# A change to a kernel

A Trainium2 kernel in raw Bass. Each change is traced through the code before it is run; then its result is given, and at the end why.

## The inputs

The reference program's inputs, by name, type and shape:

~~~text
L0_attn_x: float32 [8, 256, 256]
L0_attn_Wq: float32 [256, 256]
L0_attn_bq: float32 [256]
L0_attn_Wk: float32 [64, 256]
L0_attn_bk: float32 [64]
L0_attn_Wv: float32 [64, 256]
L0_attn_bv: float32 [64]
L0_attn_Wo: float32 [256, 256]
L0_attn_bo: float32 [256]
L0_attn_q_gain: float32 [16]
L0_ffn_router_w: float32 [8, 256]
L0_ffn_gate_w: float32 [8, 512, 256]
L0_ffn_up_w: float32 [8, 512, 256]
L0_ffn_down_w: float32 [8, 256, 512]
~~~

## The kernel

This version passes the check below. Parts that the changes do not touch are left out, as marked.

~~~python
from contextlib import ExitStack
import concourse.bass as bass
from concourse import mybir
F32, F16, BF16 = mybir.dt.float32, mybir.dt.float16, mybir.dt.bfloat16
I32 = mybir.dt.int32
ALU, ACT, AX = mybir.AluOpType, mybir.ActivationFunctionType, mybir.AxisListType
P = 128
B, S, D = 8, 256, 256
H, KVH = 16, 4
HD = D // H
E, I = 8, 512
TOP_P = 0.9
LN_EPS = 1e-5
RMS_EPS = 1.1920929e-07
NT = B * S // P
BT = 4
BLK = BT * P
KD = D // P
KI = I // P
QKVW = D + 2 * KVH * HD
QK = H + KVH
G = H // KVH
W3 = KD * I
VW = 3 * HD + 1
XS = 1024.0
WTOP = 14
TANH_C = 0.5 * 2.0 ** -WTOP / XS
H_C = 2.0 ** (-3 - 1 - 2 * WTOP - 20)
CF_C = 0.5 * 2.0 ** (3 - WTOP)
MASKED = -64.0
RANGES = {"fp": (0, 31), "wp": (3, 7), "ff": (4, 35), "ap": (8, 23), "qk": (9, 24), "a3": (10, 25), "hd": (12, 27),
          "pw": (13, 28), "os": (14, 29), "op": (15, 30), "st": (24, 35)}
CUTS = sorted({n for a, b in RANGES.values() for n in (a, b + 1) if n >= 4} | {5, 7})
RUNS = list(zip(CUTS, CUTS[1:]))
def active(n):
    return {f for f, (a, b) in RANGES.items() if a <= n <= b}
class Lane:
    def __init__(self, sem, stage, labels, extra=0):
        self.sem, self.labels = sem, labels
        self.first = RANGES[stage][0]
        self.per = len(labels)
        self.credit = self.per + extra
    def inc(self, instr, label):
        assert label in self.labels
        instr.then_inc(self.sem, 1)
    def value(self, n, label):
        return self.per * (n - self.first + 1) + self.labels.index(label) + 1
    def wait(self, eng, n, label):
        eng.wait_ge(self.sem, self.value(n, label))
BANK_USES = [
# ... lines 51 to 64 left out
USE = {"qk": 0, "op.tp": 1, "pw": 2, "sc0": 3, "fp.tp": 4, "pt0": 6, "a3": 7, "op.mm": 8, "pv0": 9, "sc1": 10,
       "fp.lg": 11, "pt1": 12}
def build(nc, d):
    with ExitStack() as ctx:
        def sb(name, shape, dt):
            return ctx.enter_context(nc.sbuf_tensor(name, shape, dt))
        def sem(name):
            return ctx.enter_context(nc.semaphore(name))
        X = sb("X", [P, NT, D], F32)
        W = sb("W", [P, E, 2, 3, W3], F16)
        room = sb("room", [P, 3 * W3], F32)
        stage = room[:, :].rearrange("p (j w) -> p j w", j=3)
        NP3 = 3 * G * P
        P32 = room[:, 0:NP3].rearrange("p (b g k) -> p b g k", b=3, g=G)
        PH, PL = (room[:, NP3 + j * NP3 // 2:NP3 + (j + 1) * NP3 // 2].bitcast(F16).rearrange(
            "p (b g k) -> p b g k", b=3, g=G) for j in range(2))
        XS16 = sb("XS16", [P, 2, 2, KD, BT, P], F16)
        HS = sb("HS", [P, 2, 2, KI, BLK], F16)
        TS = sb("TS", [P, 2, BLK], F32)
        H32 = sb("H32", [P, 2, BLK], F32)
        WT = sb("WT", [P, NT // BT, BT, E], F32)
        WTC = sb("WTC", [P, 2, BT], F32)
        MXW = sb("MXW", [P, 3], F32)
        MAW = sb("MAW", [P, 3], F32)
        PEW = sb("PEW", [P, 3], F32)
        SCW = sb("SCW", [P, 3], F32)
        GUD = sb("GUD", [P, 1], F32)
        TSC = sb("TSC", [P, E, 1], F32)
        CF = sb("CF", [P, E, 1], F32)
        RW = sb("RW", [P, KD, E], F32)
        WQKV = sb("WQKV", [P, KD, QKVW], F32)
        WO = sb("WO", [P, KD, D], F32)
        BQKV = sb("BQKV", [P, QKVW], F32)
        BO = sb("BO", [P, D], F32)
        GN = sb("GN", [P, H], F32)
        AG = sb("AG", [P, KVH, G], F32)
        SGN = sb("SGN", [P, H], F32)
        COS = sb("COS", [P, 2, HD // 2], F32)
        SIN = sb("SIN", [P, 2, HD // 2], F32)
        NSIN = sb("NSIN", [P, 2, HD // 2], F32)
        ident = sb("ident", [P, P], F32)
        ident16 = sb("ident16", [P, P], F16)
        MB = sb("MB", [P, G, P], F16)
        LOW = sb("LOW", [P, E, E], F32)
        MH = sb("MH", [P, QK], F32)
        LN = {k: (sb(f"ST{k}", [P, 6], F32), sb(f"MV{k}", [P, 2], F32), sb(f"VE{k}", [P, 1], F32),
                  sb(f"RS{k}", [P, 1], F32), sb(f"XN{k}", [P, D], F32), sb(f"XT{k}", [P, KD, P], F32))
              for k in ("f", "a")}
        NM = sb("NM", [P, 1], F32)
        EX = sb("EX", [P, E], F32)
        ES = sb("ES", [P, 1], F32)
        EC = sb("EC", [P, 1], F32)
        PR = sb("PR", [P, E], F32)
        EQ = sb("EQ", [P, E, E], F32)
        GT = sb("GT", [P, E, E], F32)
        CUM = sb("CUM", [P, E], F32)
        QKV = sb("QKV", [P, QKVW], F32)
        SQ = sb("SQ", [P, QK * HD], F32)
        SS = sb("SS", [P, QK], F32)
        MS = sb("MS", [P, QK], F32)
        RR = sb("RR", [P, QK], F32)
        QN = sb("QN", [P, QK * HD], F32)
        RA = sb("RA", [P, QK * HD], F32)
        RB = sb("RB", [P, QK, 2, HD // 2], F32)
        QS = sb("QS", [P, H, 4, HD], F16)
        KS = sb("KS", [P, KVH, 2, 4, HD], F16)
        VR = sb("VR", [P, 2, KVH, HD], F32)
        VS = sb("VS", [P, 3, 2, KVH, VW], BF16)
        QT = sb("QT", [P, 2, 2, H // 2, P], F16)
        KT = sb("KT", [P, 2, KVH, 2, 2, P], F16)
        MX = sb("MX", [P, 2, G], F32)
        NB = sb("NB", [P, 2, G], F32)
        RC = sb("RC", [P, 2 * G], F32)
        RD = sb("RD", [P, 2 * G, HD], F32)
        OB = sb("OB", [P, 2, 2, KVH, G * HD], F32)
        OS = sb("OS", [P, D], F32)
        OT = sb("OT", [P, KD, P], F32)
        GB = [ctx.enter_context(nc.psum_tensor(f"G{i}", [P, BLK], F32)) for i in range(2)]
        UB = [ctx.enter_context(nc.psum_tensor(f"U{i}", [P, BLK], F32)) for i in range(2)]
        YB = ctx.enter_context(nc.psum_tensor("YB", [P, BLK], F32))
        BA, BB, BC = (ctx.enter_context(nc.psum_tensor(f"B{c}", [P, BLK], F32)) for c in "ABC")
# ... lines 146 to 152 left out
        items = range(2)
        L = {}
        for name, stage_, labels in [
# ... lines 156 to 158 left out
            ("p_ap", "ap", ["tp"]), ("p_qk", "qk", ["qkv"]), ("p_a3", "a3", ["qt", "kt"]),
            ("p_hd", "hd", ["sa0", "sb0", "pt0.0", "pt0.1", "pt0.2", "pv0", "sa1", "sb1", "pt1.0", "pt1.1", "pt1.2"]),
            ("p_pw", "pw", ["pv"]), ("p_op", "op", ["tp", "mm"]),
            ("a_ff", "ff", [f"{s}{i}" for i in range(8) for s in ("tanh", "hi")]),
            ("a_xt", "fp", ["xt"]), ("a_rt", "fp", ["ex"]),
            ("a_wp", "wp", [f"hi{x}.{j}" for x in items for j in range(3)]),
            ("a_ap", "ap", ["xt"]), ("a_a3", "a3", ["qhi", "khi0", "khi1", "qe"]),
            ("a_hd", "hd", [f"{s}{x}.{i}" for x in items for s, c in (("e", 8), ("h", 3)) for i in range(c)]),
            ("a_op", "op", ["ot"]),
            ("v_ff", "ff", [f"{s}{i}" for i in range(8) for s in ("t", "h")]),
            ("v_y", "ff", [f"y{i}" for i in range(8)]), ("v_wc", "ff", ["wc0", "wc1"]),
            ("v_ln", "fp", ["stats", "aggr", "eps", "xn"]), ("v_sp", "fp", ["xh", "xl"]),
            ("v_rt", "fp", ["mx", "rc", "p", "eq", "gt", "cum", "wt"]),
            ("v_wp", "wp", [f"{s}{x}" for x in items for s in ("mx.0.", "mx.1.", "mx.2.", "cl", "pe", "rc", "sc", "tsc", "gu", "cf", "lo.0.", "lo.1.", "lo.2.")]),
            ("v_al", "ap", ["stats", "aggr", "eps", "xn"]),
            ("v_qk", "qk", ["qb", "ss", "ms"]),
            ("v_a3", "a3", ["qn", "rb0", "rb1", "r", "qlo", "klo0", "klo1", "ke0", "ke1"]),
            ("v_hd", "hd", ["mx0.0", "mx0.1", "nb0.0", "mx0.2", "nb0.1", "l0.0", "l0.1", "l0.2", "rc0", "rd0", "ob0",
                            "mx1.0", "mx1.1", "nb1.0", "mx1.2", "nb1.1", "l1.0", "l1.1", "l1.2"]),
            ("v_pw", "pw", ["rc", "rd", "ob"]), ("v_op", "op", ["ad"]),
            ("g_ff", "ff", [f"lo{i}" for i in range(8)]),
            ("g_ln", "fp", ["rs"]), ("g_rt", "fp", ["eq", "b", "bp"]), ("g_wp", "wp", ["ar0", "ar1"]),
            ("g_al", "ap", ["rs", "bo"]), ("g_qk", "qk", ["sq", "rr", "sg", "v1", "r1", "v2", "r2", "v3"]), ("g_a3", "a3", ["ra"]),
            ("g_os", "os", ["os"]),
            ("g_hd", "hd", ["k0.0", "k0.1", "k1.0", "k1.1"]),
        ]:
            extra = {"p_y": 4, "v_y": 4, "a_wp": 3, "v_wp": 13, "g_wp": 1}.get(name, 0)
            L[name] = Lane(sem(name), stage_, labels, extra)
        def give_credit(eng, prefix):
            for name, lane in L.items():
                if name.startswith(prefix):
                    eng.sem_inc(lane.sem, lane.credit)
        def wait_apart(lane, eng, n, label):
            lane.wait(eng, n, label)
            if not isinstance(n, int):
                eng.sem_inc(s_apart, 1)
        def steps(eng, body):
            for a, b in RUNS:
                if b - a == 1:
                    body(a, active(a))
                else:
                    with eng.Fori(a, b) as n:
                        body(n, active(a))
        def blk(n):
            return ((n - 4) // BT) % (NT // BT)
        def xpar(n):
            return (n // BT + 1) % 2
        def bank_ready(eng, n, act, use, banks="ABC"):
# ... lines 207 to 226 left out
        def pe_gu(eng, n, act, i):
            h, m = divmod(i, 4)
            e = (n % 4) * 2 + h
            if i == 0:
                L["v_sp"].wait(eng, n - 1 if "fp" in act else 31, "xl")
            if i % 4 == 0 and "wp" in act:
                L["a_wp"].wait(eng, n if h else n - 1, f"hi{1 - h}.2")
                L["v_wp"].wait(eng, n if h else n - 1, f"lo.2.{1 - h}")
            if i < 2:
                L["v_ff"].wait(eng, n - 1, f"h{i + 6}")
            else:
                L["v_ff"].wait(eng, n, f"h{i - 2}")
# ... lines 239 to 247 left out
        def pe_y(eng, n, i):
# ... lines 249 to 253 left out
            elif i == 4:
                L["a_ff"].wait(eng, n, "hi3")
            L["v_y"].wait(eng, n - 1 if i == 0 else n, f"y{(i - 1) % 8}")
            if isinstance(n, int) and n == 4:
                L["a_rt"].wait(eng, 3, "ex")
# ... lines 259 to 269 left out
        def pe_tp(eng, lane, ready, n, k_, bank, c):
            L[ready].wait(eng, n, "xn")
            for k in range(KD):
                mm = eng.transpose(bank[:, c + k * P:c + (k + 1) * P], LN[k_][4][:, k * P:(k + 1) * P], ident[:, :])
            L[lane].inc(mm, "tp")
        def pe_lg(eng, n, bank):
            L["a_xt"].wait(eng, n, "xt")
            for k in range(KD):
                mm = eng.matmul(bank[:, 0:E], LN["f"][5][:, k, :], RW[:, k, :], start=(k == 0), stop=(k == KD - 1))
            L["p_lg"].inc(mm, "lg")
        def pe_qkv(eng, n, act):
            bank_ready(eng, n, act, "qk")
            L["a_ap"].wait(eng, n - 1, "xt")
            for k in range(KD):
                mm = eng.matmul(BA[:, 0:QKVW], LN["a"][5][:, k, :], WQKV[:, k, :], start=(k == 0), stop=(k == KD - 1))
            L["p_qk"].inc(mm, "qkv")
# ... lines 286 to 318 left out
        def pe_pt(eng, n, act, it):
            for b, bank in enumerate((BA, BB, BC)):
                if b == 0:
                    L["g_hd"].wait(eng, n, f"k{it}.0")
                elif b == 1:
                    L["a_hd"].wait(eng, n, f"e{it}.7")
                else:
                    L["g_hd"].wait(eng, n, f"k{it}.1")
                bank_ready(eng, n, act, f"pt{it}", "ABC"[b])
                for g in range(G):
                    mm = eng.transpose(bank[:, g * P:(g + 1) * P], P32[:, b, g, :], ident[:, :])
                L["p_hd"].inc(mm, f"pt{it}.{b}")
# ... lines 331 to 345 left out
        def pe_op_tp(eng, n, act):
            bank_ready(eng, n, act, "op.tp")
            L["g_os"].wait(eng, n - 1, "os")
            for k in range(KD):
                mm = eng.transpose(BB[:, k * P:(k + 1) * P], OS[:, k * P:(k + 1) * P], ident[:, :])
            L["p_op"].inc(mm, "tp")
        def pe_op_mm(eng, n, act):
            if "a3" not in act:
                bank_ready(eng, n, act, "op.mm")
            L["a_op"].wait(eng, n, "ot")
            for k in range(KD):
                mm = eng.matmul(BB[:, D:2 * D], OT[:, k, :], WO[:, k, :], start=(k == 0), stop=(k == KD - 1))
            L["p_op"].inc(mm, "mm")
# ... lines 359 to 393 left out
        def act_tanh(eng, n, i):
            e = (n % 4) * 2 + i // 4
            L["p_gu"].wait(eng, n, f"gu{i}")
            wait_apart(L["v_ff"], eng, n - 1 if i < 2 else n, f"h{(i - 2) % 8}")
            L["a_ff"].inc(eng.activation(TS[:, i % 2, :], GB[i % 2][:, :], ACT.Tanh, scale=TSC[:, e, :]), f"tanh{i}")
        def act_hi(eng, n, i):
            h, m = divmod(i, 4)
            L["v_ff"].wait(eng, n, f"h{i}")
            if m == 0:
                L["p_y"].wait(eng, n if h else n - 1, "y3" if h else "y7")
            L["a_ff"].inc(eng.activation(HS[:, h, 0, m, :], H32[:, i % 2, :], ACT.Copy), f"hi{i}")
        def act_xt(eng, n, bank=None, both=False):
            L["p_fp"].wait(eng, n, "tp")
            if both:
                L["p_ap"].wait(eng, n, "tp")
            L["v_sp"].wait(eng, n - 1, "xl")
            L["p_lg"].wait(eng, n - 1, "lg")
            L["a_xt"].inc(eng.activation(LN["f"][5][:, :, :].rearrange("p a b -> p (a b)"),
                                         (BA if bank is None else bank)[:, 0:D], ACT.Copy), "xt")
        def act_rt(eng, n, bank):
            L["p_lg"].wait(eng, n, "lg")
            L["v_rt"].wait(eng, n, "mx")
            L["a_rt"].inc(eng.activation(EX[:, :], bank[:, 0:E], ACT.Exp, bias=NM[:, 0:1], accum_out=ES[:, 0:1]), "ex")
        def act_wp(eng, n, x, js):
            e = 2 * (n - 4) + 1 + x
            wait_apart(L["v_wp"], eng, n, f"sc{x}")
            for j in js:
                L["a_wp"].inc(eng.activation(W[:, e, 0, j, :], stage[:, j, :], ACT.Copy, scale=SCW[:, j:j + 1]), f"hi{x}.{j}")
        def act_exps(eng, n, it, qt, heads):
            kv = 2 * (n % 2) + it
            L["v_hd"].wait(eng, n, f"nb{it}.{qt}")
            wait_apart(L["p_hd"], eng, n if it else n - 1, "pt0.2" if it else "pt1.2")
            for g in heads:
                if qt == 0:
                    s, p = BA[:, g * P:(g + 1) * P], P32[:, 0, g, :]
                else:
                    s = (BB, BC)[g // 2][:, (g % 2) * 2 * P:(g % 2 + 1) * 2 * P].rearrange("p (a b) -> p a b", a=2)
                    p = P32[:, 1:3, g, :]
                L["a_hd"].inc(eng.activation(p, s, ACT.Exp, bias=NB[:, qt, g:g + 1], scale=AG[:, kv, g:g + 1]),
                              f"e{it}.{qt * G + g}")
        def act_ph(eng, n, it):
            L["p_hd" if it else "p_pw"].wait(eng, n, "pv0" if it else "pv")
            for b, bank in enumerate((BA, BB, BC)):
                L["p_hd"].wait(eng, n, f"pt{it}.{b}")
                L["a_hd"].inc(eng.activation(PH[:, b, :, :].rearrange("p a b -> p (a b)"), bank[:, :], ACT.Copy), f"h{it}.{b}")
        def act_ap_xt(eng, n):
            L["p_ap"].wait(eng, n, "tp")
            L["p_qk"].wait(eng, n, "qkv") if not isinstance(n, int) or n > 8 else None
            L["a_ap"].inc(eng.activation(LN["a"][5][:, :, :].rearrange("p a b -> p (a b)"), BA[:, D:2 * D], ACT.Copy), "xt")
        def act_a3_hi(eng, n):
            L["v_a3"].wait(eng, n, "r")
            L["p_a3"].wait(eng, n - 1, "kt")
            q = RA[:, 0:H * HD].rearrange("p (h c) -> p h c", c=HD)
            k = RA[:, H * HD:].rearrange("p (h c) -> p h c", c=HD)
            L["a_a3"].inc(eng.activation(QS[:, :, 0:4:2, :], q.unsqueeze(2).broadcast_to([P, H, 2, HD]), ACT.Copy), "qhi")
            for s in range(2):
                L["a_a3"].inc(eng.activation(KS[:, :, :, s, :], k.unsqueeze(2).broadcast_to([P, KVH, 2, HD]), ACT.Copy), f"khi{s}")
        def act_qe(eng, n):
            wait_apart(L["p_a3"], eng, n, "qt")
            L["a_a3"].inc(eng.activation(QT[:, ((n - 10) // 2) % 2, n % 2, :, :].rearrange("p a b -> p (a b)"),
                                         BA[:, :].bitcast(F16), ACT.Copy), "qe")
        def act_ot(eng, n):
            L["p_op"].wait(eng, n, "tp")
            L["p_op"].wait(eng, n - 1, "mm")
            L["a_op"].inc(eng.activation(OT[:, :, :].rearrange("p a b -> p (a b)"), BB[:, 0:D], ACT.Copy), "ot")
        def act_body(eng, n, act):
            first = isinstance(n, int) and n == 4
            last = isinstance(n, int) and n == 7
            for p in range(16):
# ... lines 463 to 473 left out
                if p == 2 and "a3" in act:
                    act_a3_hi(eng, n)
                if p in (4, 12) and "wp" in act and not (last and p == 12):
                    act_wp(eng, n, p // 8, (0, 1))
                if p in (4, 12) and "hd" in act:
                    act_exps(eng, n, p // 8, 1, (0, 1))
                if p == 5 and "fp" in act:
                    act_xt(eng, n, both="ap" in act)
                if p == 5 and "ap" in act:
                    act_ap_xt(eng, n)
                if p in (5, 13) and "wp" in act and not (last and p == 13):
                    act_wp(eng, n, p // 8, (2,))
                if p in (7, 15) and "hd" in act:
                    act_ph(eng, n, p // 8)
                if p == 9 and "a3" in act:
# ... lines 489 to 493 left out
        def dve_t(eng, n, i):
            L["a_ff"].wait(eng, n, f"tanh{i}")
            L["v_ff"].inc(eng.scalar_tensor_tensor(TS[:, i % 2, :], TS[:, i % 2, :], 1.0, GB[i % 2][:, :],
                                                   ALU.add, ALU.mult), f"t{i}")
        def dve_h(eng, n, i):
            L["v_ff"].wait(eng, n, f"t{i}")
            m, j = (n, i - 2) if i >= 2 else (n - 1, i + 6)
            L["a_ff"].wait(eng, m, f"hi{j}")
            L["g_ff"].wait(eng, m, f"lo{j}")
            L["v_ff"].inc(eng.scalar_tensor_tensor(H32[:, i % 2, :], TS[:, i % 2, :], H_C, UB[i % 2][:, :],
                                                   ALU.mult, ALU.mult), f"h{i}")
        def dve_wc(eng, n, act, h):
            e = (n % 4) * 2 + h
            if h == 0:
                L["v_rt"].wait(eng, n - 1 if "fp" in act else 31, "wt")
            L["v_y"].wait(eng, n if h else n - 1, "y3" if h else "y7")
            L["v_wc"].inc(eng.tensor_tensor(WTC[:, h, :], WT[:, blk(n), :, e], CF[:, e, :].broadcast_to([P, BT]),
                                            ALU.mult), f"wc{h}")
        def dve_y(eng, n, i):
            h, m = divmod(i, 4)
            L["p_y"].wait(eng, n, f"y{i}")
            L["v_y"].wait(eng, n - 1 if h == 0 else n, f"y{(i + 4) % 8}")
            L["v_wc"].wait(eng, n - 1 if h == 0 else n, f"wc{1 - h}")
            b = blk(n) if h else blk(n - 1)
            x = X[:, b * BT + m, :]
            L["v_y"].inc(eng.scalar_tensor_tensor(x, YB[:, 0:D], WTC[:, 1 - h, m:m + 1], x, ALU.mult, ALU.add), f"y{i}")
        def dve_ln(eng, n, lane, k, t):
            ST, MV, VE, _, _, _ = LN[k]
            L[lane].inc(eng.bn_stats(ST[:, :], X[:, t, :]), "stats")
            wait_apart(L[lane], eng, n, "stats")
            L[lane].inc(eng.bn_aggr(MV[:, :], ST[:, :]), "aggr")
            L[lane].wait(eng, n, "aggr")
            L[lane].inc(eng.tensor_scalar(VE[:, :], MV[:, 1:2], LN_EPS, None, ALU.add), "eps")
        def dve_xn(eng, n, lane, glane, k, t, free):
            _, MV, _, RS, XN, _ = LN[k]
            L[glane].wait(eng, n, "rs")
            L[free].wait(eng, n - 1, "tp")
            L[lane].inc(eng.tensor_scalar(XN[:, :], X[:, t, :], MV[:, 0:1], RS[:, 0:1], ALU.subtract, ALU.mult), "xn")
        def dve_split(eng, n):
            XT = LN["f"][5]
            par, c = (n // BT) % 2, n % BT
            L["a_xt"].wait(eng, n, "xt")
            L["p_gu"].wait(eng, n - 1, "gu7") if not (isinstance(n, int) and n < 5) else None
            L["v_sp"].inc(eng.tensor_scalar(XS16[:, par, 0, :, c, :], XT[:, :, :], XS, None, ALU.mult), "xh")
            L["v_sp"].wait(eng, n, "xh")
            L["v_sp"].inc(eng.scalar_tensor_tensor(XS16[:, par, 1, :, c, :], XT[:, :, :], XS, XS16[:, par, 0, :, c, :],
                                                   ALU.mult, ALU.subtract), "xl")
        def dve_rt1(eng, n, bank):
            L["p_lg"].wait(eng, n, "lg")
            L["v_rt"].inc(eng.tensor_reduce(NM[:, :], bank[:, 0:E], AX.X, ALU.max, negate=True), "mx")
        def dve_rt2(eng, n):
            L["a_rt"].wait(eng, n, "ex")
            L["v_rt"].inc(eng.reciprocal(EC[:, :], ES[:, :]), "rc")
            L["v_rt"].wait(eng, n, "rc")
            L["v_rt"].inc(eng.tensor_scalar(PR[:, :], EX[:, :], EC[:, 0:1], None, ALU.mult), "p")
            L["v_rt"].wait(eng, n, "p")
            pf = PR[:, :].unsqueeze(1).broadcast_to([P, E, E])
            pe = PR[:, :].unsqueeze(2).broadcast_to([P, E, E])
            L["v_rt"].inc(eng.tensor_tensor(EQ[:, :, :], pf, pe, ALU.is_equal), "eq")
            L["v_rt"].inc(eng.tensor_tensor(GT[:, :, :], pf, pe, ALU.is_gt), "gt")
        def dve_rt3(eng, n):
            L["g_rt"].wait(eng, n, "bp")
            L["v_rt"].inc(eng.tensor_reduce(CUM[:, :], EQ[:, :, :], AX.X, ALU.add), "cum")
            L["v_rt"].wait(eng, n, "cum")
            L["v_rt"].inc(eng.scalar_tensor_tensor(WT[:, (n // BT) % (NT // BT), n % BT, :], CUM[:, :], TOP_P, PR[:, :],
                                                   ALU.is_le, ALU.mult), "wt")
        def dve_mx(eng, n, x, js):
            e = 2 * (n - 4) + 1 + x
            for j in js:
                eng.wait_ge(s_w[j], 16 * (e + 1))
                L["v_wp"].inc(eng.tensor_reduce(MXW[:, j:j + 1], stage[:, j, :], AX.X, ALU.max,
                                                apply_absolute_value=True), f"mx.{j}.{x}")
        def dve_scale(eng, n, x):
            e = 2 * (n - 4) + 1 + x
            L["g_wp"].wait(eng, n, f"ar{x}")
            L["v_wp"].inc(eng.tensor_scalar(MAW[:, :], MAW[:, :], 1e-30, None, ALU.max), f"cl{x}")
            L["v_wp"].wait(eng, n, f"cl{x}")
            L["v_wp"].inc(eng.tensor_scalar(PEW[:, :].bitcast(I32), MAW[:, :].bitcast(I32), 0x7F800000, None,
                                            ALU.bitwise_and), f"pe{x}")
            L["v_wp"].wait(eng, n, f"pe{x}")
            L["v_wp"].inc(eng.reciprocal(SCW[:, :], PEW[:, :]), f"rc{x}")
            L["v_wp"].wait(eng, n, f"rc{x}")
            L["v_wp"].inc(eng.tensor_scalar(SCW[:, :], SCW[:, :], 2.0 ** WTOP, None, ALU.mult), f"sc{x}")
            L["v_wp"].inc(eng.tensor_scalar(TSC[:, e, :], PEW[:, 0:1], TANH_C, None, ALU.mult), f"tsc{x}")
            L["v_wp"].inc(eng.tensor_tensor(GUD[:, :], PEW[:, 0:1], PEW[:, 1:2], ALU.mult), f"gu{x}")
            L["v_wp"].wait(eng, n, f"gu{x}")
            L["v_wp"].inc(eng.tensor_scalar(CF[:, e, :], GUD[:, :], PEW[:, 2:3], CF_C, ALU.mult, ALU.mult), f"cf{x}")
        def dve_wlo(eng, n, x, js):
            e = 2 * (n - 4) + 1 + x
            for j in js:
                L["a_wp"].wait(eng, n, f"hi{x}.{j}")
                L["v_wp"].inc(eng.scalar_tensor_tensor(W[:, e, 1, j, :], stage[:, j, :], SCW[:, j:j + 1], W[:, e, 0, j, :],
                                                       ALU.mult, ALU.subtract), f"lo.{j}.{x}")
        def dve_qb(eng, n):
            L["p_qk"].wait(eng, n, "qkv")
            L["g_qk"].wait(eng, n - 1, "v3")
            L["v_qk"].inc(eng.tensor_tensor(QKV[:, :], BA[:, 0:QKVW], BQKV[:, :], ALU.add), "qb")
        def dve_ss(eng, n):
            L["g_qk"].wait(eng, n, "sq")
            L["v_qk"].inc(eng.tensor_reduce(SS[:, :], SQ[:, :].rearrange("p (h c) -> p h c", c=HD), AX.X, ALU.add), "ss")
            L["v_qk"].wait(eng, n, "ss")
            L["v_qk"].inc(eng.tensor_scalar(MS[:, :], SS[:, :], 1.0 / HD, RMS_EPS, ALU.mult, ALU.add), "ms")
        def dve_qn(eng, n):
            L["g_qk"].wait(eng, n - 1, "sg")
            L["v_a3"].inc(eng.tensor_tensor(QN[:, :].rearrange("p (h c) -> p h c", c=HD),
                                            QKV[:, 0:QK * HD].rearrange("p (h c) -> p h c", c=HD),
                                            RR[:, :].unsqueeze(2).broadcast_to([P, QK, HD]), ALU.mult), "qn")
        def dve_rb(eng, n, a):
            L["v_a3"].wait(eng, n, "qn")
            q4 = QN[:, :].rearrange("p (h a c) -> p h a c", a=2, c=HD // 2)
            table = (SIN, NSIN)[a]
            L["v_a3"].inc(eng.tensor_tensor(RB[:, :, a, :], q4[:, :, 1 - a, :],
                                            table[:, n % 2, :].unsqueeze(1).broadcast_to([P, QK, HD // 2]), ALU.mult), f"rb{a}")
        def dve_r(eng, n):
            L["v_a3"].wait(eng, n, "rb1")
            L["g_a3"].wait(eng, n, "ra")
            L["v_a3"].inc(eng.tensor_tensor(RA[:, :], RA[:, :], RB[:, :, :, :].rearrange("p h a c -> p (h a c)"), ALU.add), "r")
        def dve_a3_lo(eng, n):
            q = RA[:, 0:H * HD].rearrange("p (h c) -> p h c", c=HD)
            k = RA[:, H * HD:].rearrange("p (h c) -> p h c", c=HD)
            L["a_a3"].wait(eng, n, "qhi")
            L["v_a3"].inc(eng.tensor_tensor(QS[:, :, 1:4:2, :], q.unsqueeze(2).broadcast_to([P, H, 2, HD]),
                                            QS[:, :, 0:4:2, :], ALU.subtract), "qlo")
            L["a_a3"].wait(eng, n, "khi1")
            for s in range(2):
                L["v_a3"].inc(eng.tensor_tensor(KS[:, :, :, 2 + s, :], k.unsqueeze(2).broadcast_to([P, KVH, 2, HD]),
                                                KS[:, :, :, s, :], ALU.subtract), f"klo{s}")
        def dve_ke(eng, n, act):
            L["p_a3"].wait(eng, n, "kt")
            if "op" in act:
                L["p_op"].wait(eng, n, "mm")
            b16 = BB[:, :].bitcast(F16)[:, 0:KVH * P].rearrange("p (a b) -> p a b", a=KVH)
            par, t = ((n - 10) // 2) % 2, n % 2
            for h in range(2):
                lo, hi = h * P // 2, (h + 1) * P // 2
                L["v_a3"].inc(eng.tensor_copy(KT[lo:hi, par, :, h, t, :], b16[lo:hi, :, :]), f"ke{h}")
        def dve_max(eng, n, it):
            kv = 2 * (n % 2) + it
            def top(j):
                x = (BA[:, :].rearrange("p (g k) -> p g k", g=G) if j == 0 else
                     (BB, BC)[j - 1][:, :].rearrange("p (g k) -> p g k", g=2))
                out = MX[:, 0, :] if j == 0 else MX[:, 1, 2 * j - 2:2 * j]
                L["v_hd"].inc(eng.tensor_reduce(out, x, AX.X, ALU.max), f"mx{it}.{j}")
            def bias(qt, label):
                L["v_hd"].wait(eng, n, label)
                L["a_hd"].wait(eng, n if it else n - 1, f"e{1 - it}.{7 if qt else 3}")
                L["v_hd"].inc(eng.scalar_tensor_tensor(NB[:, qt, :], MX[:, qt, :], -1.0, AG[:, kv, :], ALU.mult, ALU.mult),
                              f"nb{it}.{qt}")
            L["p_hd"].wait(eng, n, f"sa{it}")
            top(0)
            L["p_hd"].wait(eng, n, f"sb{it}")
            top(1)
            bias(0, f"mx{it}.0")
            top(2)
            bias(1, f"mx{it}.2")
        def dve_pl(eng, n, it, bs):
            for b in bs:
                L["a_hd"].wait(eng, n, f"h{it}.{b}")
                L["v_hd"].inc(eng.tensor_tensor(PL[:, b, :, :].rearrange("p a b -> p (a b)"), (BA, BB, BC)[b][:, :],
                                                PH[:, b, :, :].rearrange("p a b -> p (a b)"), ALU.subtract), f"l{it}.{b}")
        def dve_sum(eng, n, lane, sfx, plane, plabel):
            o = BC[:, 0:2 * G * VW].rearrange("p (g c) -> p g c", c=VW)
            L[plane].wait(eng, n, plabel)
            L[lane].inc(eng.reciprocal(RC[:, :], o[:, :, VW - 1]), f"rc{sfx}")
            L[lane].inc(eng.tensor_reduce(RD[:, :, :], o[:, :, 0:3 * HD].rearrange("p g (s c) -> p g c s", s=3), AX.X, ALU.add),
                        f"rd{sfx}")
        def dve_ob(eng, n, lane, sfx, m, kv):
            L[lane].wait(eng, n, f"rd{sfx}")
            L[lane].inc(eng.tensor_tensor(OB[:, ((m - 12) // 2) % 2, :, kv, :].rearrange("p t (g c) -> p t g c", c=HD),
                                          RD[:, :, :].rearrange("p (t g) c -> p t g c", t=2),
                                          RC[:, :].rearrange("p (t g) -> p t g", t=2).unsqueeze(3).broadcast_to([P, 2, G, HD]),
                                          ALU.mult), f"ob{sfx}")
        def dve_op(eng, n):
            L["p_op"].wait(eng, n, "mm")
            L["g_al"].wait(eng, n - 7, "bo")
            x = X[:, n - 15, :]
            L["v_op"].inc(eng.tensor_tensor(x, BB[:, D:2 * D], x, ALU.add), "ad")
        def dve_fp_ready(eng, n, act):
            if isinstance(n, int) and n < 5:
                eng.wait_ge(s_x0 if n < 4 else s_x1, 16 if n < 4 else 16 * (NT // BT - 1))
            if not isinstance(n, int) and "op" in act or isinstance(n, int) and n > 15:
                L["v_op"].wait(eng, n - 1, "ad")
        def dve_body(eng, n, act):
            first = isinstance(n, int) and n == 4
            last = isinstance(n, int) and n == 7
            for p in range(16):
# ... lines 680 to 692 left out
                    dve_sum(eng, n, "v_pw", "", "p_pw", "pv")
                if p == 2 and "a3" in act:
                    dve_r(eng, n)
                if p in (3, 11) and "hd" in act:
                    dve_max(eng, n, p // 8)
                if p == 3 and not first or p == 11:
                    dve_y(eng, n, i)
                if p == 3 and "ap" in act:
                    dve_xn(eng, n, "v_al", "g_al", "a", n - 8, "p_ap")
                if p == 5 and "a3" in act:
# ... lines 703 to 715 left out
                if p == 10 and "hd" in act:
                    dve_sum(eng, n, "v_hd", "0", "p_hd", "pv0")
                if p == 14 and "fp" in act:
                    dve_rt1(eng, n, BA)
                    dve_rt2(eng, n)
                if "wp" in act and not (last and p > 8):
                    if p in (1, 9):
                        dve_mx(eng, n, p // 8, (0, 1))
                    if p in (3, 11):
                        dve_mx(eng, n, p // 8, (2,))
                        dve_scale(eng, n, p // 8)
                    if p in (5, 13):
                        dve_wlo(eng, n, p // 8, (0, 1))
                    if p in (7, 15):
                        dve_wlo(eng, n, p // 8, (2,))
                if first and p < 8 and p % 2 == 0:
                    dve_rt1(eng, i, (BA, BB, BC, YB)[i])
                if first and p < 8 and p % 2 == 1:
                    dve_rt2(eng, i)
                    dve_rt3(eng, i)
                if p % 2 == 0:
                    if i > 0 and i not in (2, 6) and not (first and i < 5):
                        dve_y(eng, n, i - 1)
                    if p == 2 and "ap" in act:
                        L["v_y"].wait(eng, n, "y0")
                        dve_ln(eng, n, "v_al", "a", n - 8)
                    dve_t(eng, n, i)
# ... lines 743 to 754 left out
        def pool_lo(eng, n, i):
            h, m = divmod(i, 4)
            L["a_ff"].wait(eng, n, f"hi{i}")
            L["g_ff"].inc(eng.tensor_tensor(HS[:, h, 1, m, :], H32[:, i % 2, :], HS[:, h, 0, m, :], ALU.subtract), f"lo{i}")
        def pool_rs(eng, n, vlane, glane, k):
            _, _, VE, RS, _, _ = LN[k]
            L[vlane].wait(eng, n, "eps")
            L[glane].inc(eng.tensor_tensor(RS[:, :], VE[:, :], MH[:, 0:1], ALU.pow), "rs")
        def pool_rank(eng, n):
            L["v_rt"].wait(eng, n, "gt")
            L["g_rt"].inc(eng.tensor_tensor(EQ[:, :, :], EQ[:, :, :], LOW[:, :, :], ALU.mult), "eq")
            L["g_rt"].wait(eng, n, "eq")
            L["g_rt"].inc(eng.tensor_tensor(EQ[:, :, :], EQ[:, :, :], GT[:, :, :], ALU.add), "b")
            L["g_rt"].wait(eng, n, "b")
            L["g_rt"].inc(eng.tensor_tensor(EQ[:, :, :], EQ[:, :, :], PR[:, :].unsqueeze(1).broadcast_to([P, E, E]), ALU.mult), "bp")
        def pool_wp(eng, n, x):
            wait_apart(L["v_wp"], eng, n, f"mx.2.{x}")
            L["g_wp"].inc(eng.partition_all_reduce(MAW[:, :], MXW[:, :], P, bass.bass_isa.ReduceOp.max), f"ar{x}")
        def pool_bo(eng, n):
            wait_apart(L["v_al"], eng, n, "xn")
            x = X[:, n - 8, :]
            L["g_al"].inc(eng.tensor_tensor(x, x, BO[:, :], ALU.add), "bo")
        def pool_sq(eng, n):
            L["v_qk"].wait(eng, n, "qb")
            L["g_qk"].inc(eng.tensor_tensor(SQ[:, :], QKV[:, 0:QK * HD], QKV[:, 0:QK * HD], ALU.mult), "sq")
        def pool_rr(eng, n):
            L["v_qk"].wait(eng, n, "ms")
            L["g_qk"].inc(eng.tensor_tensor(RR[:, :], MS[:, :], MH[:, :], ALU.pow), "rr")
            L["g_qk"].wait(eng, n, "rr")
            L["g_qk"].inc(eng.tensor_tensor(RR[:, 0:H], RR[:, 0:H], SGN[:, :], ALU.mult), "sg")
        def pool_ra(eng, n):
            L["v_a3"].wait(eng, n, "qn")
            L["v_a3"].wait(eng, n - 1, "klo1")
            L["a_a3"].wait(eng, n - 1, "khi1")
            c8 = HD // 2
            L["g_a3"].inc(eng.tensor_tensor(RA[:, :].rearrange("p (h c) -> p h c", c=c8), QN[:, :].rearrange("p (h c) -> p h c", c=c8),
                                            COS[:, n % 2, :].unsqueeze(1).broadcast_to([P, 2 * QK, c8]), ALU.mult), "ra")
        def pool_v(eng, n):
            v = QKV[:, QK * HD:].rearrange("p (h c) -> p h c", c=HD)
            vs = VS[:, ((n - 9) // 2) % 3, (n + 1) % 2, :, :]
            L["g_qk"].inc(eng.tensor_copy(vs[:, :, 0:HD], v), "v1")
            wait_apart(L["g_qk"], eng, n, "v1")
            L["g_qk"].inc(eng.tensor_tensor(VR[:, 0, :, :], v, vs[:, :, 0:HD], ALU.subtract), "r1")
            L["g_qk"].wait(eng, n, "r1")
            L["g_qk"].inc(eng.tensor_copy(vs[:, :, HD:2 * HD], VR[:, 0, :, :]), "v2")
            wait_apart(L["g_qk"], eng, n, "v2")
            L["g_qk"].inc(eng.tensor_tensor(VR[:, 1, :, :], VR[:, 0, :, :], vs[:, :, HD:2 * HD], ALU.subtract), "r2")
            L["g_qk"].wait(eng, n, "r2")
            L["g_qk"].inc(eng.tensor_copy(vs[:, :, 2 * HD:3 * HD], VR[:, 1, :, :]), "v3")
        def pool_mask(eng, n, it, j):
            b, e = ((0, 3), (2, 7))[j]
            wait_apart(L["a_hd"], eng, n, f"e{it}.{e}")
            L["g_hd"].inc(eng.affine_select(out=P32[:, b, :, :], in_=P32[:, b, :, :], compare_op=ALU.is_ge, fill=0.0,
                                            base=0, pattern=[[0, G], [-1, P]], channel_multiplier=1), f"k{it}.{j}")
        def pool_os(eng, n, act):
            L["v_pw"].wait(eng, n if "pw" in act else 28, "ob")
            if "op" in act:
                L["p_op"].wait(eng, n, "tp")
            L["g_os"].inc(eng.tensor_copy(OS[:, :], OB[:, ((n - 14) // 2) % 2, n % 2, :, :].rearrange("p a b -> p (a b)")), "os")
        def pool_body(eng, n, act):
            first = isinstance(n, int) and n == 4
            last = isinstance(n, int) and n == 7
            for p in range(16):
                i = p // 2
                if p == 0 and "fp" in act:
                    pool_rs(eng, n, "v_ln", "g_ln", "f")
                if p == 1 and "a3" in act:
                    pool_ra(eng, n)
                if p in (3, 11) and "wp" in act and not (last and p == 11):
                    pool_wp(eng, n, p // 8)
                if p == 2 and "ap" in act:
                    pool_rs(eng, n, "v_al", "g_al", "a")
                if p == 4 and "os" in act:
# ... lines 828 to 848 left out
        def _(eng):
            xt = d["x"].rearrange("(n p) d -> p n d", p=P)
            eng.dma_start(X[:, 0:BT, :], xt[:, 0:BT, :]).then_inc(s_x0, 16)
            def load_expert(e):
                for j, w in enumerate(("gate", "up", "down")):
                    eng.dma_start(stage[:, j, :], d[w][e]).then_inc(s_w[j], 16)
            load_expert(0)
            for b in range(1, NT // BT):
                eng.dma_start(X[:, b * BT:(b + 1) * BT, :], xt[:, b * BT:(b + 1) * BT, :]).then_inc(s_x1, 16)
            for e in range(1, E):
                n, x = (e - 1) // 2 + 4 - e % 2, e % 2
                for j, w in enumerate(("gate", "up", "down")):
                    L["v_wp"].wait(eng, n, f"lo.{j}.{x}")
                    eng.dma_start(stage[:, j, :], d[w][e]).then_inc(s_w[j], 16)
            def store(n, t):
                L["v_y"].wait(eng, n, "y3")
                eng.dma_start(d["out"][t, :, :], X[:, t, :]).then_inc(s_st, 16)
            for a, b in RUNS:
# ... lines 867 to 872 left out
            for t in range(NT - BT, NT):
                L["v_y"].wait(eng, 36, "y3")
                eng.dma_start(d["out"][t, :, :], X[:, t, :]).then_inc(s_st, 16)
            eng.wait_ge(s_st, 16 * NT)
        @block.gpsimd
        def _(eng):
# ... lines 879 to 891 left out
            for n in range(4):
                pool_rs(eng, n, "v_ln", "g_ln", "f")
                if n == 1:
                    pool_wp(eng, 3, 1)
            eng.affine_select(out=MB[:, :, :], in_=MB[:, :, :], compare_op=ALU.is_ge, fill=MASKED, base=0,
                              pattern=[[0, G], [-1, P]], channel_multiplier=1).then_inc(s_i2, 1)
            eng.memset(KT[:, :, :, :, :, :], 0.0).then_inc(s_i2, 1)
            eng.memset(VS[:, :, :, :, :], 1.0).then_inc(s_i2, 1)
# ... lines 900 to 925 left out
        def _(eng):
            give_credit(eng, "v_")
            eng.wait_ge(s_i1, N_I1)
            for n in range(5):
# ... lines 930 to 933 left out
                    dve_scale(eng, 3, 1)
                if n > 0:
                    dve_split(eng, n - 1)
                if n == 3:
                    dve_wlo(eng, 3, 1, range(2))
                if n < 4:
                    dve_xn(eng, n, "v_ln", "g_ln", "f", n, "p_fp")
                if n == 1:
                    dve_mx(eng, 3, 1, range(3))
            dve_wlo(eng, 3, 1, (2,))
            eng.wait_ge(s_aw, 16 * 11)
            eng.tensor_scalar(SGN[:, :], GN[:, :], 0.0, 2.0, ALU.is_ge, ALU.mult).then_inc(s_ag, 1)
            eng.tensor_scalar(NSIN[:, :, :], SIN[:, :, :], -1.0, None, ALU.mult).then_inc(s_ag, 1)
            eng.wait_ge(s_ag, 1)
            eng.tensor_scalar(SGN[:, :], SGN[:, :], -1.0, None, ALU.add).then_inc(s_ag, 1)
            eng.wait_ge(s_ag, 3)
            eng.scalar_tensor_tensor(AG[:, :, :].rearrange("p a b -> p (a b)"), GN[:, :], float(HD) ** -0.5, SGN[:, :],
                                     ALU.mult, ALU.mult).then_inc(s_ag, 1)
            eng.wait_ge(s_ag, 4)
            steps(eng, lambda n, act: dve_body(eng, n, act))
# ... lines 954 to 956 left out
        def _(eng):
            give_credit(eng, "p_")
            eng.wait_ge(s_i1, N_I1)
            eng.wait_ge(s_rw, 16)
            for n in range(4):
                if n > 1:
                    L["a_xt"].wait(eng, n - 2, "xt")
                pe_tp(eng, "p_fp", "v_ln", n, "f", GB[n % 2], 0)
                pe_lg(eng, n, (BA, BB, BC, YB)[n])
            steps(eng, lambda n, act: pe_body(eng, n, act))
            for m in range(4):
                pe_y(eng, 36, m)
def kernel(**inputs):
# ... lines 970 to 972 left out
    def ktile(w):
        return np.ascontiguousarray(w.T.reshape(-1, P, w.shape[0]).transpose(1, 0, 2))
    def experts(w):
        return np.ascontiguousarray(np.stack([ktile(w[e]).reshape(P, -1) for e in range(E)]))
# ... lines 977 to 991 left out
    aps = {k: nc.dram_tensor(f"in_{k}", v.shape, mybir.dt.from_np(v.dtype), kind="ExternalInput").ap()
           for k, v in arrays.items()}
    aps["out"] = nc.dram_tensor("out_y", (NT, P, D), F32, kind="ExternalOutput").ap()
# ... lines 995 to 998 left out
~~~

## The check

Each version is built for the chip and then run in the instruction-level simulator with its race detector on. The run must end, and the outputs must be finite and agree with the reference within bounds. A version can fail by a data race, a semaphore race, a deadlock, NaN or inf, wrong values, a read of memory that it has not written, or a refusal by the build. The simulator fills memory that was never written with NaN and refuses most reads of bytes that still belong to an earlier tile. The race detector takes semaphore waits and drains, with what follows from them, as order. Queue order serves between TensorE's matmuls and transposes, except in the row-tile case below; on another engine it does not order a compute instruction's write after an earlier compute instruction's read, whatever the distance. It also counts as data races, when nothing orders them, two engines on one PSUM bank and 32-partition quadrant, reads included; two matmuls from different row tiles of one tiling mode into one bank and quadrant; and two Pool instructions in which different Q7 cores both read or both write the same 16 partitions, the cores being counted from each operand's start partition. A wait on an engine's compute instruction covers its earlier compute instructions. Most reads of SBUF or PSUM bytes last written under another tensor's name are refused, padding included.

## Change 1, to the kernel above

~~~diff
--- before.py
+++ after.py
@@ -161,7 +161,7 @@
             ("p_pw", "pw", ["pv"]), ("p_op", "op", ["tp", "mm"]),
             ("a_ff", "ff", [f"{s}{i}" for i in range(8) for s in ("tanh", "hi")]),
             ("a_xt", "fp", ["xt"]), ("a_rt", "fp", ["ex"]),
-            ("a_wp", "wp", [f"hi{x}.{j}" for x in items for j in range(3)]),
+            ("a_wp", "wp", [f"{s}{x}.{j}" for x in items for s, j in (("hi", 0), ("sc", 0), ("hi", 1), ("sc", 1), ("hi", 2))]),
             ("a_ap", "ap", ["xt"]), ("a_a3", "a3", ["qhi", "khi0", "khi1", "qe"]),
             ("a_hd", "hd", [f"{s}{x}.{i}" for x in items for s, c in (("e", 8), ("h", 3)) for i in range(c)]),
             ("a_op", "op", ["ot"]),
@@ -169,7 +169,7 @@
             ("v_y", "ff", [f"y{i}" for i in range(8)]), ("v_wc", "ff", ["wc0", "wc1"]),
             ("v_ln", "fp", ["stats", "aggr", "eps", "xn"]), ("v_sp", "fp", ["xh", "xl"]),
             ("v_rt", "fp", ["mx", "rc", "p", "eq", "gt", "cum", "wt"]),
-            ("v_wp", "wp", [f"{s}{x}" for x in items for s in ("mx.0.", "mx.1.", "mx.2.", "cl", "pe", "rc", "sc", "tsc", "gu", "cf", "lo.0.", "lo.1.", "lo.2.")]),
+            ("v_wp", "wp", [f"{s}{x}" for x in items for s in ("mx.0.", "mx.1.", "mx.2.", "cl", "pe", "rc", "sc", "tsc", "gu", "cf", "lo.2.")]),
             ("v_al", "ap", ["stats", "aggr", "eps", "xn"]),
             ("v_qk", "qk", ["qb", "ss", "ms"]),
             ("v_a3", "a3", ["qn", "rb0", "rb1", "r", "qlo", "klo0", "klo1", "ke0", "ke1"]),
@@ -177,12 +177,12 @@
                             "mx1.0", "mx1.1", "nb1.0", "mx1.2", "nb1.1", "l1.0", "l1.1", "l1.2"]),
             ("v_pw", "pw", ["rc", "rd", "ob"]), ("v_op", "op", ["ad"]),
             ("g_ff", "ff", [f"lo{i}" for i in range(8)]),
-            ("g_ln", "fp", ["rs"]), ("g_rt", "fp", ["eq", "b", "bp"]), ("g_wp", "wp", ["ar0", "ar1"]),
+            ("g_ln", "fp", ["rs"]), ("g_rt", "fp", ["eq", "b", "bp"]), ("g_wp", "wp", [f"{s}{x}" for x in items for s in ("ar", "lo.0.", "lo.1.")]),
             ("g_al", "ap", ["rs", "bo"]), ("g_qk", "qk", ["sq", "rr", "sg", "v1", "r1", "v2", "r2", "v3"]), ("g_a3", "a3", ["ra"]),
             ("g_os", "os", ["os"]),
             ("g_hd", "hd", ["k0.0", "k0.1", "k1.0", "k1.1"]),
         ]:
-            extra = {"p_y": 4, "v_y": 4, "a_wp": 3, "v_wp": 13, "g_wp": 1}.get(name, 0)
+            extra = {"p_y": 4, "v_y": 4, "a_wp": 5, "v_wp": 11, "g_wp": 3}.get(name, 0)
             L[name] = Lane(sem(name), stage_, labels, extra)
         def give_credit(eng, prefix):
             for name, lane in L.items():
@@ -232,6 +232,7 @@
             if i % 4 == 0 and "wp" in act:
                 L["a_wp"].wait(eng, n if h else n - 1, f"hi{1 - h}.2")
                 L["v_wp"].wait(eng, n if h else n - 1, f"lo.2.{1 - h}")
+                L["g_wp"].wait(eng, n if h else n - 1, f"lo.1.{1 - h}")
             if i < 2:
                 L["v_ff"].wait(eng, n - 1, f"h{i + 6}")
             else:
@@ -419,6 +420,8 @@
             wait_apart(L["v_wp"], eng, n, f"sc{x}")
             for j in js:
                 L["a_wp"].inc(eng.activation(W[:, e, 0, j, :], stage[:, j, :], ACT.Copy, scale=SCW[:, j:j + 1]), f"hi{x}.{j}")
+                if j < 2:
+                    L["a_wp"].inc(eng.activation(stage[:, j, :], stage[:, j, :], ACT.Copy, scale=SCW[:, j:j + 1]), f"sc{x}.{j}")
         def act_exps(eng, n, it, qt, heads):
             kv = 2 * (n % 2) + it
             L["v_hd"].wait(eng, n, f"nb{it}.{qt}")
@@ -474,7 +477,7 @@
                 if p == 2 and "a3" in act:
                     act_a3_hi(eng, n)
                 if p in (4, 12) and "wp" in act and not (last and p == 12):
-                    act_wp(eng, n, p // 8, (0, 1))
+                    act_wp(eng, n, p // 8, (0,))
                 if p in (4, 12) and "hd" in act:
                     act_exps(eng, n, p // 8, 1, (0, 1))
                 if p == 5 and "fp" in act:
@@ -482,7 +485,7 @@
                 if p == 5 and "ap" in act:
                     act_ap_xt(eng, n)
                 if p in (5, 13) and "wp" in act and not (last and p == 13):
-                    act_wp(eng, n, p // 8, (2,))
+                    act_wp(eng, n, p // 8, (1, 2))
                 if p in (7, 15) and "hd" in act:
                     act_ph(eng, n, p // 8)
                 if p == 9 and "a3" in act:
@@ -578,12 +581,11 @@
             L["v_wp"].inc(eng.tensor_tensor(GUD[:, :], PEW[:, 0:1], PEW[:, 1:2], ALU.mult), f"gu{x}")
             L["v_wp"].wait(eng, n, f"gu{x}")
             L["v_wp"].inc(eng.tensor_scalar(CF[:, e, :], GUD[:, :], PEW[:, 2:3], CF_C, ALU.mult, ALU.mult), f"cf{x}")
-        def dve_wlo(eng, n, x, js):
+        def dve_wlo(eng, n, x):
             e = 2 * (n - 4) + 1 + x
-            for j in js:
-                L["a_wp"].wait(eng, n, f"hi{x}.{j}")
-                L["v_wp"].inc(eng.scalar_tensor_tensor(W[:, e, 1, j, :], stage[:, j, :], SCW[:, j:j + 1], W[:, e, 0, j, :],
-                                                       ALU.mult, ALU.subtract), f"lo.{j}.{x}")
+            L["a_wp"].wait(eng, n, f"hi{x}.2")
+            L["v_wp"].inc(eng.scalar_tensor_tensor(W[:, e, 1, 2, :], stage[:, 2, :], SCW[:, 2:3], W[:, e, 0, 2, :],
+                                                   ALU.mult, ALU.subtract), f"lo.2.{x}")
         def dve_qb(eng, n):
             L["p_qk"].wait(eng, n, "qkv")
             L["g_qk"].wait(eng, n - 1, "v3")
@@ -627,7 +629,7 @@
             for h in range(2):
                 lo, hi = h * P // 2, (h + 1) * P // 2
                 L["v_a3"].inc(eng.tensor_copy(KT[lo:hi, par, :, h, t, :], b16[lo:hi, :, :]), f"ke{h}")
-        def dve_max(eng, n, it):
+        def dve_max(eng, n, it, qt):
             kv = 2 * (n % 2) + it
             def top(j):
                 x = (BA[:, :].rearrange("p (g k) -> p g k", g=G) if j == 0 else
@@ -639,13 +641,15 @@
                 L["a_hd"].wait(eng, n if it else n - 1, f"e{1 - it}.{7 if qt else 3}")
                 L["v_hd"].inc(eng.scalar_tensor_tensor(NB[:, qt, :], MX[:, qt, :], -1.0, AG[:, kv, :], ALU.mult, ALU.mult),
                               f"nb{it}.{qt}")
-            L["p_hd"].wait(eng, n, f"sa{it}")
-            top(0)
-            L["p_hd"].wait(eng, n, f"sb{it}")
-            top(1)
-            bias(0, f"mx{it}.0")
-            top(2)
-            bias(1, f"mx{it}.2")
+            if qt == 0:
+                L["p_hd"].wait(eng, n, f"sa{it}")
+                top(0)
+                L["p_hd"].wait(eng, n, f"sb{it}")
+                top(1)
+                bias(0, f"mx{it}.0")
+            else:
+                top(2)
+                bias(1, f"mx{it}.2")
         def dve_pl(eng, n, it, bs):
             for b in bs:
                 L["a_hd"].wait(eng, n, f"h{it}.{b}")
@@ -693,10 +697,13 @@
                     dve_sum(eng, n, "v_pw", "", "p_pw", "pv")
                 if p == 2 and "a3" in act:
                     dve_r(eng, n)
-                if p in (3, 11) and "hd" in act:
-                    dve_max(eng, n, p // 8)
-                if p == 3 and not first or p == 11:
-                    dve_y(eng, n, i)
+                if p in (3, 11):
+                    if "hd" in act:
+                        dve_max(eng, n, p // 8, 0)
+                    if not (first and p == 3):
+                        dve_y(eng, n, i)
+                    if "hd" in act:
+                        dve_max(eng, n, p // 8, 1)
                 if p == 3 and "ap" in act:
                     dve_xn(eng, n, "v_al", "g_al", "a", n - 8, "p_ap")
                 if p == 5 and "a3" in act:
@@ -719,15 +726,12 @@
                     dve_rt1(eng, n, BA)
                     dve_rt2(eng, n)
                 if "wp" in act and not (last and p > 8):
-                    if p in (1, 9):
-                        dve_mx(eng, n, p // 8, (0, 1))
-                    if p in (3, 11):
-                        dve_mx(eng, n, p // 8, (2,))
+                    if p % 8 in (0, 1, 2):
+                        dve_mx(eng, n, p // 8, (p % 8,))
+                    if p % 8 == 4:
                         dve_scale(eng, n, p // 8)
-                    if p in (5, 13):
-                        dve_wlo(eng, n, p // 8, (0, 1))
-                    if p in (7, 15):
-                        dve_wlo(eng, n, p // 8, (2,))
+                    if p % 8 == 7:
+                        dve_wlo(eng, n, p // 8)
                 if first and p < 8 and p % 2 == 0:
                     dve_rt1(eng, i, (BA, BB, BC, YB)[i])
                 if first and p < 8 and p % 2 == 1:
@@ -770,6 +774,10 @@
         def pool_wp(eng, n, x):
             wait_apart(L["v_wp"], eng, n, f"mx.2.{x}")
             L["g_wp"].inc(eng.partition_all_reduce(MAW[:, :], MXW[:, :], P, bass.bass_isa.ReduceOp.max), f"ar{x}")
+        def pool_wlo(eng, n, x, j):
+            e = 2 * (n - 4) + 1 + x
+            L["a_wp"].wait(eng, n, f"sc{x}.{j}")
+            L["g_wp"].inc(eng.tensor_tensor(W[:, e, 1, j, :], stage[:, j, :], W[:, e, 0, j, :], ALU.subtract), f"lo.{j}.{x}")
         def pool_bo(eng, n):
             wait_apart(L["v_al"], eng, n, "xn")
             x = X[:, n - 8, :]
@@ -820,8 +828,11 @@
                     pool_rs(eng, n, "v_ln", "g_ln", "f")
                 if p == 1 and "a3" in act:
                     pool_ra(eng, n)
-                if p in (3, 11) and "wp" in act and not (last and p == 11):
-                    pool_wp(eng, n, p // 8)
+                if "wp" in act and not (last and p > 8):
+                    if p % 8 == 3:
+                        pool_wp(eng, n, p // 8)
+                    if p % 8 in (5, 6):
+                        pool_wlo(eng, n, p // 8, p % 8 - 5)
                 if p == 2 and "ap" in act:
                     pool_rs(eng, n, "v_al", "g_al", "a")
                 if p == 4 and "os" in act:
@@ -858,7 +869,7 @@
             for e in range(1, E):
                 n, x = (e - 1) // 2 + 4 - e % 2, e % 2
                 for j, w in enumerate(("gate", "up", "down")):
-                    L["v_wp"].wait(eng, n, f"lo.{j}.{x}")
+                    L["g_wp" if j < 2 else "v_wp"].wait(eng, n, f"lo.{j}.{x}")
                     eng.dma_start(stage[:, j, :], d[w][e]).then_inc(s_w[j], 16)
             def store(n, t):
                 L["v_y"].wait(eng, n, "y3")
@@ -893,6 +904,8 @@
                 pool_rs(eng, n, "v_ln", "g_ln", "f")
                 if n == 1:
                     pool_wp(eng, 3, 1)
+            for j in range(2):
+                pool_wlo(eng, 3, 1, j)
             eng.affine_select(out=MB[:, :, :], in_=MB[:, :, :], compare_op=ALU.is_ge, fill=MASKED, base=0,
                               pattern=[[0, G], [-1, P]], channel_multiplier=1).then_inc(s_i2, 1)
             eng.memset(KT[:, :, :, :, :, :], 0.0).then_inc(s_i2, 1)
@@ -934,13 +947,11 @@
                     dve_scale(eng, 3, 1)
                 if n > 0:
                     dve_split(eng, n - 1)
-                if n == 3:
-                    dve_wlo(eng, 3, 1, range(2))
                 if n < 4:
                     dve_xn(eng, n, "v_ln", "g_ln", "f", n, "p_fp")
                 if n == 1:
                     dve_mx(eng, 3, 1, range(3))
-            dve_wlo(eng, 3, 1, (2,))
+            dve_wlo(eng, 3, 1)
             eng.wait_ge(s_aw, 16 * 11)
             eng.tensor_scalar(SGN[:, :], GN[:, :], 0.0, 2.0, ALU.is_ge, ALU.mult).then_inc(s_ag, 1)
             eng.tensor_scalar(NSIN[:, :, :], SIN[:, :, :], -1.0, None, ALU.mult).then_inc(s_ag, 1)
~~~

### Trace

1. The hunks, in order.
 - Lane `a_wp` gains `sc{x}.0` and `sc{x}.1`, which makes 10 labels.
 - `v_wp` drops `lo.0`/`lo.1` and has 22 labels.
 - `g_wp` gains `lo.0`/`lo.1` and has 6 labels; the extras become 5, 11 and 3.
 - `pe_gu` adds a `g_wp` wait.
 - `act_wp` adds an in-place scaling of `stage[:, j, :]` for j < 2.
 - The ACT slots become (0,) at p 4/12 and (1, 2) at p 5/13.
 - `dve_wlo` keeps only plane 2.
 - `dve_max` is split around `dve_y`.
 - `dve_mx` moves to p%8 in (0,1,2), `dve_scale` to p%8 == 4 and `dve_wlo` to p%8 == 7.
 - `pool_wlo` is new, at p%8 5 and 6 and after the Pool prologue loop.
 - The DMA waits for planes 0 and 1 move to `g_wp`, and the DVE prologue is trimmed.

2. Lane counts. `value` is `per * (n - first + 1) + index + 1`, with first = 3.
 - `v_wp`: the credit is 22 + 11 = 33. At n=3, `mx.0.1` has index 11, so its value is 22 + 12 = 34, the first increment after the credit.
 - `a_wp`: the credit is 15, and `hi1.0` at n=3 is 10 + 5 + 1 = 16.
 - `g_wp`: the credit is 9, and `ar1` at n=3 is 6 + 3 + 1 = 10.
 - Issue order in the loop matches the labels: ACT does hi0, sc0, hi1, sc1, hi2; Pool does ar, lo.0, lo.1; DVE does mx.0 to mx.2, seven scale steps, then lo.2.
 - The ACT prologue call is left out. The arithmetic closes the counts for the printed parts.

3. Operands. The added activation takes fp32 SBUF input and output, and a `[P, 1]` scale as the `hi` activation does. `pool_wlo` subtracts fp16 `W[:, e, 0, j, :]` from fp32 `stage` into fp16, all in SBUF, which is the dtype pattern of `pool_lo`. SCW is the reciprocal of a power of two times 2^14, so the scaled copy is exact in the normal range and the low part is the same number as before. Nothing here suggests a refusal or wrong values.

4. Could the in-place copy disturb its neighbour? At n=4, p=4, x=0, j=0, ACT issues:
 `activation(W[:, 1, 0, 0, :], stage[:, 0, :], ACT.Copy, ...)`, label `hi0.0`;
 `activation(stage[:, 0, :], stage[:, 0, :], ACT.Copy, ...)`, label `sc0.0`.
 The first reads 1024 fp32 per partition of plane 0 (W3 = 2 * 512). The second writes exactly those bytes. The only wait is `wait_apart(L["v_wp"], eng, n, f"sc{x}")`, ahead of both. Nothing waits on `hi0.0` before the write. The check says that queue order on an engine other than TensorE does not order a write after an earlier read, whatever the distance. The Trainium skill's ScalarE page says that back-to-back ACTIVATEs overlap by about 93 ns, so the queue alone is no completion order. This pair is unordered on every schedule.

5. Does anything else order that pair? `pool_wlo` waits for `sc0.0`, which is later than the write. The DVE `lo.2` waits for `hi0.2`, later as well. The passing code waits in comparable places, for example `L["v_ln"]`'s `wait_apart(L[lane], eng, n, "stats")` before MV is rewritten, and `g_rt` between `eq` and `b`. The write/read pair is therefore a data race. It recurs for j=1 at p=5, and for x=1.

6. Other readers of the rescaled plane. DVE `mx.0`/`mx.1` read the raw values; ACT waits for `sc{x}`, a later increment on that lane, which covers those reads. The DMA refill of plane 0 waits for `g_wp` `lo.0.x`; Pool's read came after `sc{x}.0`, whose wait covers ACT's earlier read and write. Plane 2 is never rescaled, and its refill waits for `lo.2.x` in `v_wp`. Those accesses are ordered.

7. Cyclic waits at n=4, x=0. DVE p=0..2 does mx for expert 1, whose loads wait for n=3 `lo.*.1`. Pool p=3 waits for `mx.2.0`, DVE p=4 for `ar0`, ACT p=4 for `sc0`, Pool p=5 for `sc0.0`, Pool p=6 for `sc0.1` from ACT p=5, and DVE p=7 for `hi0.2`. The chain moves forward; no cycle is visible in printed lines. Parts of the bodies are left out.

8. Last trip, n=7. The guard is `"wp" in act and not (last and p > 8)`. The old slots 9 and 11 for x=1 were excluded by it. The new first slot is `p % 8 in (0, 1, 2)`, and p=8 satisfies `p % 8 == 0` while 8 > 8 is false. So `dve_mx(eng, 7, 1, (0,))` is issued with e = 2 * 3 + 1 + 1 = 8, and it runs `eng.wait_ge(s_w[0], 144)`. `load_expert(0)` and e=1..7 add 16 each to `s_w[0]`, 128 in all. DVE stops there for ever. Pool's slots are 3, 5 and 6, so p=11, 13 and 14 are excluded; the fault is DVE's alone.

9. The split of `dve_max`. Between `bias(0)` and `top(2)` comes `dve_y`, which reads YB and updates X. `top(2)` reads BC after the same `sb` wait, and the label order mx.0, mx.1, nb.0, mx.2, nb.1 is kept. `dve_y` at p=3 waits for `p_y`; PE's issue order lies partly in left-out lines, so no more is claimed.

10. New PE wait: `g_wp` `lo.1.{1-h}` also covers `lo.0`, since it comes later on Pool, so the low weights are visible to PE together with the `v_wp` wait for plane 2.

11. Weighing. Two faults are certain: the unordered ACT read then write on `stage`, met at n=4 at the latest, and the DVE wait for 144 against a maximum of 128, met at n=7. The race comes several trips earlier, so the forecast is a data race, with the hang behind it should the detector report only at the end.

Verdict before the run: it fails with a data race (chance of passing: 2 in 100).

### Result

The version deadlocked.

~~~text
DeadlockException: Deadlock detected!
simulate(): machine quiescent with 53 timeline(s) still parked — deadlock:
  core 0 I-102: parked on SemWait { wait: SyncWait { sync_type: semaphore, id: 131, ant_name: Some("v_y"), wait_mode: sem_ge_imm, wait_value: Some(172), wait_reg: None }, receive_overhead_ns: 0 }
  core 0 I-1831: parked on SemWait { wait: SyncWait { sync_type: semaphore, id: 130, ant_name: Some("v_ff"), wait_mode: sem_ge_imm, wait_value: Some(74), wait_reg: None }, receive_overhead_ns: 4 }
  core 0 I-4345: parked on SemWait { wait: SyncWait { sync_type: semaphore, id: 104, ant_name: Some("s_w0"), wait_mode: sem_ge_imm, wait_value: Some(144), wait_reg: None }, receive_overhead_ns: 7 }
  core 0 I-455: parked on SemWait { wait: SyncWait { sync_type: semaphore, id: 122, ant_name: Some("a_ff"), wait_mode: sem_ge_imm, wait_value: Some(74), wait_reg: None }, receive_overhead_ns: 35 }
[cut]
~~~

## Trying a fix

Step 8 holds: `s_w0` parked at 144 is DVE's p=8 wait; `v_ff` and `a_ff` at 74 await h4 and hi4 of n=7. The message is cut. The DVE guard must exclude p=8. Step 4's unordered ACT pair also needs a wait on `hi{x}.{j}`.

~~~diff
--- before.py
+++ after.py
@@ -422,4 +422,5 @@
                 L["a_wp"].inc(eng.activation(W[:, e, 0, j, :], stage[:, j, :], ACT.Copy, scale=SCW[:, j:j + 1]), f"hi{x}.{j}")
                 if j < 2:
+                    L["a_wp"].wait(eng, n, f"hi{x}.{j}")
                     L["a_wp"].inc(eng.activation(stage[:, j, :], stage[:, j, :], ACT.Copy, scale=SCW[:, j:j + 1]), f"sc{x}.{j}")
         def act_exps(eng, n, it, qt, heads):
@@ -726,5 +727,5 @@
                     dve_rt1(eng, n, BA)
                     dve_rt2(eng, n)
-                if "wp" in act and not (last and p > 8):
+                if "wp" in act and not (last and p >= 8):
                     if p % 8 in (0, 1, 2):
                         dve_mx(eng, n, p // 8, (p % 8,))
~~~

With p=8 excluded at n=7, the last wait on `s_w[0]` is 128, which expert 7's load supplies. The new ACT wait counts an increment already issued on the same engine, so it cannot deadlock and changes no lane count. The risk lies in trips after n=7, which the hang hid, above all the split `dve_max` from n=12, where left-out PE and bank lines decide. A pass is more likely than not. Chance of passing: 80 in 100.

The patched version passed the check.

The run confirms the two hunks together; the patched version was not run on a chip. The guard hunk cures the hang. The ACT wait orders the rewrite of `stage` after the read of it. The try says that the pair "needs a wait": the check's rule asks for a wait or a drain, but no run shows the need. `pool_body` has the same guard, harmless at slots 11, 13 and 14.

## Why change 1 failed

The deciding rule is the code's arithmetic: a wait above the total that the loads supply is never met. Before the change the `wp` work for x=1 in `dve_body` began at slot 9, by `if p in (1, 9)`, so `p > 8` excluded it whole; the move to slot 8 took it out of the guard's reach. A chip would hang too: no ninth load exists to raise the semaphore.

The trace in hindsight. Step 8 found the real cause with the right numbers. Step 11 went wrong by ranking step 4's pair ahead of it.

Step 4 took `hi0.0`, which reads `stage[:, 0, :]`, and `sc0.0`, which rewrites it, as a sure report. The failing run had passed that pair at n=4, and the printed part of its cut message names only the deadlock. The patched version puts a wait between the two, so its pass does not show how the detector treats them without one. The check's rule speaks for a race; no printed message bears it out. The Trainium skill's ScalarE page, as step 4 reports it, gives an overlap of about 93 ns; that is a timing, not a ruling on an in-place rewrite.

Step 5 supported the race with parallels that do not bear it out. The waits on `stats` and on `eq` guard reads of freshly written data.

Step 8's count was arithmetic on printed lines with no such doubt, and deserved the forecast.

To carry over. When work moves to other slots of an unrolled loop, evaluate the last-trip guard at each new slot number and compare the wait value it issues with the total the loads can supply. A wait above that total is a firmer finding than a same-engine overwrite whose treatment by the detector is in doubt.
